# A change to a kernel

A Trainium2 kernel in raw Bass. Each change is traced through the code before it is run; then its result is given, and at the end why.

## The inputs

From the reference program:

~~~python
kernel_name = 'mk_conv_preact_d4_conv_nchw512_r4_4277fc'
~~~

The reference program's inputs, by name, type and shape:

~~~text
x: float32 [16, 128, 56, 56]
L0_conv_v_init: float32 [8, 16, 16]
L0_conv_weight: float32 [128, 1]
L0_conv_bias: float32 [128, 1]
L1_conv_dw_w: float32 [128, 1, 3, 3]
L1_conv_dw_b: float32 [128]
L1_conv_ln_g: float32 [128]
L1_conv_ln_b: float32 [128]
L1_conv_off_w: float32 [128, 288]
L1_conv_off_b: float32 [288]
L1_conv_mask_w: float32 [128, 144]
L1_conv_mask_b: float32 [144]
L1_conv_in_w: float32 [128, 128]
L1_conv_in_b: float32 [128]
L1_conv_out_w: float32 [128, 128]
L1_conv_out_b: float32 [128]
L2_conv_w_qkv: float32 [1536, 128]
L2_conv_window_tokens: float32 [128]
L2_conv_ln_w: float32 [32]
L2_conv_ln_b: float32 [32]
L2_conv_w_qk: float32 [1024, 512]
L2_conv_b_qk: float32 [1024]
L2_conv_w_out: float32 [128, 512]
L2_conv_b_out: float32 [128]
L3_conv_weight: float32 [128, 128, 3, 3]
L3_conv_bias: float32 [128]
L3_conv_mask_weight: float32 [128]
L3_conv_filter: float32 [128, 1]
~~~

## The kernel

This version passes the check below. Parts that the changes do not touch are left out, as marked.

~~~python
from contextlib import ExitStack
import concourse.bass as bass
from concourse import mybir
F32 = mybir.dt.float32
I32 = mybir.dt.int32
ALU = mybir.AluOpType
ACT = mybir.ActivationFunctionType
AX = mybir.AxisListType
N, C, H, W = 16, 128, 56, 56
PIX = H * W
GN_EPS = 1e-5
LN_EPS = 1e-5
# ... lines 13 to 15 left out
G1, P9, CG = 16, 9, 8
ROWS = 8
CHUNKS = H // ROWS
CH = ROWS * W
HALF = W // 2
# ... lines 21 to 23 left out
TY, TX, TR = 8, 14, 7
PT = TY * TX
IMGR, IMGC = TR + 4, T4 + 4
NH, DH, WS = 16, 32, 7
NWY = W // WS
NTOK = WS * WS + 1
PAIRS = NWY * NWY // 2
SLOT = 64
# ... lines 32 to 34 left out
SHIFTS = 5
TAPS = SHIFTS * SHIFTS
RING = 2
OFFS = 3 * P9 * G1
HN = P9 * T4 * G1
N64 = T4 * G1
# ... lines 41 to 51 stand in the diff
class Signal:
    def __init__(self, sem, per, prime):
        self.sem, self.per, self.prime = sem, per, prime
    def after(self, n):
        return n + self.prime
    def at(self, i, k=None):
        return i * self.per + (self.per if k is None else k) + self.prime
class Chain:
    def __init__(self, eng, sem):
        self.eng, self.sem, self.base, self.n = eng, sem, 0, 0
# ... lines 62 to 67 left out
    def step(self, ins):
        self.mark(ins)
        self.settle()
    def mark(self, ins):
        ins.then_inc(self.sem, 1)
# ... lines 73 to 75 left out
def build(nc, a):
    with ExitStack() as ctx:
        def sb(name, shape, dt=F32):
            return ctx.enter_context(nc.sbuf_tensor(name, shape, dt))
        def sem(name):
            return ctx.enter_context(nc.semaphore(name))
        ident = sb("ident", [C, C])[:, :]
        gavg = sb("gavg", [C, C])[:, :]
        posidx = sb("posidx", [C, 2, W])
        pos, idx = posidx[:, 0, :], posidx[:, 1, :]
# ... lines 86 to 92 stand in the diff
        convw = sb("convw", [C, 9, C])
        inb_row = sb("inb_row", [PT, C])
        offb_row = sb("offb_row", [PT, OFFS])
        lnw_row = sb("lnw_row", [C, 2, DH])
        cols = sb("cols", [C, 32])
        b0, dwb, lng, lnb, outb, bout, cb, mw, filt, wtok = (cols[:, k:k + 1] for k in range(10))
        dww = cols[:, 10:19]
# ... lines 100 to 103 left out
        dwbc = cols[:, 30:31]
        w0 = sb("w0", [C, C])
        w0s = sb("w0s", [C, C])
        r0 = sb("r0", [C, N])
        q0 = sb("q0", [C, N])
        b0c = sb("b0c", [C, N])
        mu0 = sb("mu0", [C, 1])
        eps_col = sb("eps_col", [C, 1])
        mvs = sb("mvs", [C, 3, CHUNKS, 6])
        sm = sb("sm", [C, 48])
        near = sb("near", [C, NEAR + 2])
        ones = sb("ones", [C, PT])
        neg1 = sb("neg1", [C, 1])
        stack = sb("stack", [C, SLOT])
        varsel = sb("varsel", [C, CHUNKS, CHUNKS])
        far = sb("far", [1, 1], I32)
        xa = sb("xa", [C, PIX])
        xb = sb("xb", [C, PIX])
        vp = sb("vp", [C, H + 2, W + 2])
        xa_rows = xa[:, :].rearrange("c (a y n) -> c y a n", a=TY, y=TR)
        xa_tile = xa[:, :].rearrange("c (a y b t) -> c y t a b", a=TY, y=TR, t=T4)
# ... lines 125 to 127 left out
        vp_in = vp[:, 1:H + 1, 1:W + 1]
# ... lines 129 to 136 left out
        arena = sb("arena", [C, ARENA])
# ... lines 138 to 145 left out
        cv = carver()
# ... lines 147 to 151 left out
        gm0 = [cv(6) for _ in range(2)]
        u0, wu0 = cv(N), cv(N)
        colT, rowT = cv(3 * C), cv(2 * C)
        aat, bbt, b2, b4 = cv(2 * C), cv(2 * C), cv(2 * C + 1), cv(C + 1)
        vi = cv(L)
        uw, uwp = cv(2), cv(2)
# ... lines 158 to 164 stand in the diff
        y1g = y1.rearrange("c (y t p) -> c y t p", y=TR, t=T4)
        cv = carver(CB_AT)
        om_later = cv(3 * HN)
        hat_later = cv(6 * HN).rearrange("p (a c n) -> p a c n", a=3, c=2)
        kw = [cv(TAPS * N64) for _ in range(2)]
        prod = cv(RING * SHIFTS * T4 * C).rearrange("p (u k n) -> p u k n", u=RING, k=SHIFTS)
        total = cv(2 * T4 * C).rearrange("p (r n) -> p r n", r=2)
        dc = cv(T4 * PT)
        mx1, sx1, rx1 = (sb(f"softmax_{k}", [C, N64])[:, :] for k in ("max", "sum", "over_sum"))
        cv = carver(G_AT)
# ... lines 175 to 177 left out
        cv = carver(CB_AT + 3 * HN)
        my, dist, acc, part, at0 = cv(HN), cv(HN), cv(T4 * C), cv(T4 * C), cv(2 * P9 * T4)
# ... lines 180 to 182 left out
        cv = carver(CB_AT)
# ... lines 184 to 186 left out
        cv = carver(CB_AT + HATS)
# ... lines 188 to 193 left out
        cv = carver(G_AT)
        x1c = cv(PIX)
        var_rows, sd_rows = cv(CH), cv(CH)
        sdt = [cv(CH).rearrange("c (t p) -> c t p", t=T4) for _ in range(4)]
        x1c_tile = x1c.rearrange("c (a y b t) -> c y t a b", a=TY, y=TR, t=T4)
        cv = carver(G_AT)
# ... lines 200 to 204 left out
        cv = carver(G_AT)
# ... lines 206 to 209 left out
        t8s = sb("t8s", [C, 6, 8])
        t8 = [t8s[:, k, :] for k in range(6)]
        cv = carver(G_AT)
        mk = cv(PIX).rearrange("p (h w) -> p h w", h=H)
        axy, rsum, rtmp = cv(2 * W), cv(2 * W), cv(2 * W)
        ps = ctx.enter_context(nc.psum_tensor("ps", [C, 8, 512], F32))
        wfd = nc.dram_tensor("windows_out", (NWY * NWY, NTOK, INNER), F32, kind="Internal").ap()
        signals = []
        def sig(name, per=1, prime=PRIME):
            signals.append(Signal(sem(name), per, prime))
            return signals[-1]
# ... lines 221 to 225 left out
        a_xt = [sig("a_xt0", 16), sig("a_xt1", 16)]
        a_gram = [sig("a_gram0"), sig("a_gram1")]
        a_cols, a_gm, a_var, a_sd = sig("a_cols"), sig("a_gm"), sig("a_var"), sig("a_sd")
        a_dr, a_scaled = sig("a_dr"), sig("a_scaled")
        c_d, c_p = sem("cov_dve"), sem("cov_pe")
        p_d, p_p = sig("pow_dve", POW_D), sig("pow_pe", POW_P)
        p_ls, p_sd = sig("pow_lambda"), sig("pow_sqrt")
        s_w0, s_cen, s_set = sem("w0_ready"), sem("centre_ready"), sem("set_up_done")
        s_zero = sem("image_zeroed")
        x_in, x_out = sig("x_in", 16), sig("x_out", 16 * CHUNKS)
        xb_s = sig("x_moved")
        l0_w, l0_p, l0_e = sig("l0_weights"), sig("l0_psum", CHUNKS), sig("l0_sbuf", CHUNKS)
        gn_st, gn_gm, gn_var, gn_sd, gn_ab = ([sig(f"gn{g}_{k}") for g in range(3)] for k in
                                              ("stats", "group", "var", "sd", "ab"))
# ... lines 240 to 245 stand in the diff
        y1_g = sig("gelu_tiles", TR)
        of_p, of_s = sig("off_psum", 2 * TR), sig("mask_shifted", 2 * TR)
        of_h, mk_e, ht_s = (sig(k, 2 * TR) for k in ("off_read", "mask_exp", "hats"))
        k_z, k_s = sig("taps_zeroed", TR), sig("tap_rows_built", 3 * TR)
        pr_s, pr_u = sig("prod_ready", SHIFTS * TR), sig("prod_used", SHIFTS * TR)
        sum_s, dc_p, dc_s, oo_p, rs_s = (sig(k, TR) for k in ("sum_sbuf", "sum_turned", "dc_sbuf", "out1_psum",
                                                              "res1_added"))
        nf_d, nf_p, nf_s, l1_s = sig("near_sbuf"), sig("near_psum"), sig("far_sbuf"), sig("l1_done")
# ... lines 254 to 256 left out
        l2_z, xw_s = sig("l2_zeroed", 5), sig("xwin", NWY)
        qk_p, qk_a, qk_d = sig("qk_psum", 8 * NWY), sig("qk_sbuf_act", 4 * NWY), sig("qk_sbuf_dve", 4 * NWY)
        s_p, s_s, v_p, v_s, ex_s = (sig(k, PAIRS) for k in ("s_psum", "s_shifted", "v_psum", "v_sbuf", "exps"))
        tr_p, tr_a, tr_d = sig("et_psum", 2 * PAIRS), sig("et_sbuf_act", PAIRS), sig("et_sbuf_dve", PAIRS)
        pv_p, o_s = sig("pv_psum", PAIRS), sig("o_sbuf", PAIRS)
        wf_out = [sig("wf_out0", 16 * PAIRS), sig("wf_out1", 16 * PAIRS)]
        wq_in, tok_in = sig("wqk2_loaded", 16), sig("tok_loaded", 32)
        (tk_v, tk_sd, tk_s, tk_g, gt_p, gt_s, q2_p, q2_s, s2_h, s2_p, s2_m, s2_e, a2_s, a2_p, a2_t) = (
            sig(k) for k in ("tok_var", "tok_sd", "tok_normed", "tok_gelu", "gft_psum", "gft_sbuf", "qk2_psum",
                             "qk2_sbuf", "s2_half", "s2_psum", "s2_shifted", "s2_exp", "a2_sbuf", "a2t_psum",
                             "a2t_sbuf"))
        wfs_in = [sig(f"wfs_loaded{u}", 32 * len(range(u, HALVES, 3))) for u in range(3)]
        ag_p, ag_s = sig("agg_psum", HALVES), sig("agg_sbuf", HALVES)
        y2_p, y2_s = sig("y2_psum", WS), sig("y2_added", WS)
# ... lines 271 to 276 stand in the diff
        def alone(eng):
            eng.sem_inc(s_passed, 1)
        def is_far(eng, n):
            eng.wait_ge(nf_s.sem, nf_s.at(n))
            alone(eng)
# ... lines 282 to 295 left out
        def _(sp):
            loads = [(ident, a["c_mats"][:, 0, :]), (mask16, a["c_mats"][:, 1, :]), (gavg, a["c_mats"][:, 2, :]),
                     (mean128, a["c_mats"][:, 3, :]), (posidx[:, :, :], a["c_pos"]), (cols[:, 0:27], a["cols"]),
# ... lines 299 to 314 left out
            def load_x(n):
                sp.dma_start(y1, a["x"][bass.ds(n, 1)].rearrange("a c n -> c (a n)")).then_inc(x_in.sem, 16)
# ... lines 317 to 328 left out
            def far_rows(n):
                with sp.If(is_far(sp, n)):
                    sp.wait_ge(f_go, 1)
                    sp.dma_start(xa[:, :], a["x"][bass.ds(n, 1)].rearrange("a c n -> c (a n)")).then_inc(f_x, 16)
                    rows_out = a["img_rows"].rearrange("(a y h) x c -> a y (h x c)", a=TY, y=TR)
                    for ty in range(TY):
                        own_tiles = slice(ty * TX, (ty + 1) * TX)
# ... lines 336 to 338 left out
                        sp.dma_start(at0[own_tiles, 0:P9 * T4], a["c_places"][0:1, 0:P9 * T4].rearrange(
                            "a n -> (a n)").partition_broadcast(TX)).then_inc(f_t, 16)
                        sp.dma_start(at0[own_tiles, P9 * T4:], a["c_places"][ty * 2 * TR:ty * 2 * TR + 1, P9 * T4:].rearrange(
                            "a n -> (a n)").partition_broadcast(TX)).then_inc(f_t, 16)
                        sp.dma_start(first_x[own_tiles, :], a["c_places"].rearrange("(b k) n -> b k n", k=2 * T4)[
                            :, 0, P9 * T4 + T4:P9 * T4 + T4 + 1], allow_slow_non_contiguous=True).then_inc(f_t, 16)
# ... lines 345 to 379 left out
            def store(i, k):
                sp.wait_ge(c3_s.sem, c3_s.at(i, k + 1))
                sp.dma_start(a["out"][bass.ds(i, 1), :, k * CH:(k + 1) * CH].rearrange("a c n -> c (a n)"),
                             xb[:, k * CH:(k + 1) * CH]).then_inc(x_out.sem, 16)
            def sample(i, n, last):
                for s in range(PAIRS):
                    windows_out(i, s)
                    if n is not None:
                        if s == XP_AT + TWO + 1:
                            image_columns(n)
                        if s == XP_AT + TWO + 3:
# ... lines 391 to 413 left out
        def _(pool):
# ... lines 415 to 420 left out
            nc.gpsimd.memset(vp[:, :, :], 0.0).then_inc(s_init, 1)
# ... lines 422 to 438 left out
            def zero_windows(i):
                pool.wait_ge(l1_s.sem, l1_s.at(i))
                alone(pool)
                for u in range(2):
                    ins = nc.gpsimd.memset(xwb[u][:, :, NTOK:], 0.0)
                ins.then_inc(l2_z.sem, 1)
                for u in range(2):
                    ins = nc.gpsimd.memset(qk[u][:, :, NWY * NTOK:], 0.0)
                ins.then_inc(l2_z.sem, 1)
                for u in range(2):
                    ins = nc.gpsimd.memset(v_sb[u][:, :, DH:], 1.0)
                ins.then_inc(l2_z.sem, 1)
# ... lines 451 to 458 left out
        def _(pe):
# ... lines 460 to 483 left out
            with pe.Fori(0, L) as j:
# ... lines 485 to 489 left out
                nc.tensor.matmul(ps[:, 0, 0:1], mask16, it[:, 0:1], start=True, stop=True).then_inc(p_p.sem, 1)
# ... lines 491 to 510 left out
                nc.tensor.matmul(ps[:, 5, 0:2], mask16, uwp, start=True, stop=True).then_inc(p_p.sem, 1)
# ... lines 512 to 514 left out
            nc.tensor.matmul(ps[:, 1, 0:1], centre, dwb, start=True, stop=True).then_inc(s_cen, 1)
            pe.wait_ge(s_set, 1)
            def whiten(n, ks):
                if ks[0] == 0:
# ... lines 519 to 522 left out
                for k in ks:
                    if k >= 2:
                        pe.wait_ge(l0_e.sem, l0_e.at(n, k - 1))
                    nc.tensor.matmul(ps[:, 4 + k % 2, 0:CH], w0s[:, :], y1[:, k * CH:(k + 1) * CH], start=True, stop=True
                                     ).then_inc(l0_p.sem, 1)
            def group_mean(i, g, bank):
                pe.wait_ge(gn_st[g].sem, gn_st[g].at(i))
                nc.tensor.matmul(ps[:, bank, 0:2], gavg, sm[:, 10 * g:10 * g + 2], start=True, stop=True
                                 ).then_inc(gn_gm[g].sem, 1)
            def taken(s, n):
                if s == GN0_AT:
# ... lines 534 to 541 stand in the diff
                    pe.wait_ge(ln_y.sem, ln_y.at(n, min(2 * (s - BC_AT) + 2, CHUNKS)))
                elif OFF_AT <= s < OFF_AT + 2:
# ... lines 544 to 553 stand in the diff
                    mm = nc.tensor.matmul(ps[:, bank, 0:CH], weights[:, tap, :],
                                          vp[:, ROWS * k + dy:ROWS * k + dy + ROWS, dx:dx + W],
                                          start=(tap == 0), stop=(tap == P9 - 1))
                return mm
            def project_in(n, k, bank):
                pe.wait_ge(v_t.sem, v_t.at(n, k + 1))
                for t in range(T4):
                    mm = nc.tensor.matmul(ps[0:PT, bank, t * C:(t + 1) * C], sdt[k % 4][:, t, :], inw[:, :],
                                          start=True, stop=True)
                mm.then_inc(xp_p.sem, 1)
            def spread_rows(n, k, bank):
                pe.wait_ge(ln_r.sem, ln_r.at(n))
                nc.tensor.matmul(ps[:, bank, 0:CH], ident[0:CHUNKS, k:k + 1].to_broadcast([CHUNKS, C]),
                                 var_rows[0:CHUNKS, :], start=True, stop=True).then_inc(bc_p.sem, 1)
            def project_bias(t, bank):
                at = slice(32 * (t % 2), 32 * (t % 2) + 1)
# ... lines 570 to 578 stand in the diff
                    project_bias(0, 4)
                    project_tile(n, 0, 2 * (s - OFF_AT), 4).then_inc(of_p.sem, 1)
            def before5(s, n):
                if s == GN0_AT:
                    pe.wait_ge(l0_e.sem, l0_e.at(n))
# ... lines 584 to 595 stand in the diff
                        mm = nc.tensor.matmul(ps[0:CHUNKS, 5, 0:CH], varsel[:, k, :], y1[:, k * CH:(k + 1) * CH],
                                              start=(k == 0), stop=(k == CHUNKS - 1))
                    mm.then_inc(ln_v.sem, 1)
                elif BC_AT <= s < BC_AT + TWO:
                    spread_rows(n, 2 * (s - BC_AT), 5)
                elif OFF_AT <= s < OFF_AT + 2:
                    pe.wait_ge(y1_g.sem, y1_g.at(n, 1))
                    project_bias(1, 5)
                    project_tile(n, 0, 2 * (s - OFF_AT) + 1, 5)
# ... lines 605 to 656 left out
            def windows(i, n):
# ... lines 658 to 680 left out
                for s in range(PAIRS):
# ... lines 682 to 689 left out
                    if n is not None:
                        taken(s - 1, n)
# ... lines 692 to 720 left out
            def sum_taps(n, c, dy):
# ... lines 722 to 725 left out
                for dx in range(SHIFTS):
                    s = dy * SHIFTS + dx
                    half = slice(s % 2 * SLOT, (s % 2 + 1) * SLOT)
                    nc.tensor.matmul(ps[half, 3, :], ident[0:SLOT, 0:SLOT], prod[0:SLOT, ring(c, dy), dx, :],
                                     start=(s < 2), stop=(s >= TAPS - 2), skip_group_check=True)
                    mm = nc.tensor.matmul(ps[half, 4, :], ident[SLOT:PT, SLOT:], prod[SLOT:PT, ring(c, dy), dx, :],
# ... lines 732 to 742 left out
            def project_out(n, c):
                pe.wait_ge(dc_s.sem, dc_s.at(n, c + 1))
                nc.tensor.matmul(ps[:, 5, 0:CH], ident, xa_rows[:, c], start=True, stop=False)
                nc.tensor.matmul(ps[:, 5, 0:CH], outw[:, :], dc, start=False, stop=True).then_inc(oo_p.sem, 1)
            def after_windows(i, q):
# ... lines 748 to 790 left out
                elif 48 <= q < 48 + 3 * CHUNKS:
# ... lines 792 to 795 left out
                    mm = conv_row(k, k % 3, convw, dy)
# ... lines 797 to 856 left out
            def far_sample(n):
                with pe.If(is_far(pe, n)):
                    pe.wait_ge(f_x, 16)
                    for k in range(CHUNKS):
                        nc.tensor.matmul(ps[:, k, 0:CH], w0s[:, :], xa[:, k * CH:(k + 1) * CH], start=True, stop=True
                                         ).then_inc(f_l, 1)
                    with pe.Fori(0, TR) as c:
# ... lines 864 to 869 left out
                        for t in range(T4):
                            mm = nc.tensor.transpose(ps[:, 4, t * PT:(t + 1) * PT], acc[0:PT, t * C:(t + 1) * C],
                                                     ident[0:PT, 0:PT])
                        mm.then_inc(f_p, 1)
                        pe.wait_ge(f_a, c * 3 + 3)
# ... lines 875 to 882 stand in the diff
            sample_tiles(0, None)
            with pe.Fori(0, N - 1) as i:
                last_tiles(i)
                far_sample(i)
                windows(i, i + 1)
# ... lines 888 to 893 left out
        def _(act):
# ... lines 895 to 897 left out
            with act.Fori(0, N // 2) as i:
                for u in range(2):
                    act.wait_ge(a_var.sem, a_var.after(i * 2 + u + 1))
                    nc.scalar.activation(gm0[u][:, 3:4], gm0[u][:, 2:3], ACT.Sqrt, bias=eps_col[:, :], scale=-1.0
# ... lines 902 to 907 left out
            def group_sqrt(i, g):
                o = 10 * g
                act.wait_ge(gn_var[g].sem, gn_var[g].at(i))
                nc.scalar.activation(sm[:, o + 7:o + 8], sm[:, o + 6:o + 7], ACT.Sqrt, bias=eps_col[:, :], scale=-1.0
                                     ).then_inc(gn_sd[g].sem, 1)
            def whitened(n, k):
                act.wait_ge(l0_p.sem, l0_p.at(n, k + 1))
                if k == 0:
                    act.wait_ge(xb_s.sem, xb_s.at(n, 0))
                alone(act)
                nc.scalar.activation(xa[:, k * CH:(k + 1) * CH], ps[:, 4 + k % 2, 0:CH], ACT.Identity,
                                     bias=b0c[:, bass.ds(n, 1)]).then_inc(l0_e.sem, 1)
# ... lines 920 to 931 stand in the diff
                                         ).then_inc(ln_d.sem, 1)
                elif OFF_AT < s <= OFF_AT + 2:
                    if s == OFF_AT + 1:
# ... lines 935 to 953 stand in the diff
                elif s == BC_AT + TWO:
                    act.wait_ge(ln_y.sem, ln_y.at(n))
                    for y in range(TR):
                        nc.scalar.activation(y1g[:, y].rearrange("c t (a b) -> c t a b", a=TY), x1c_tile[:, y], ACT.Gelu,
                                             bias=lnb, scale=lng).then_inc(y1_g.sem, 1)
            def gather(i, b):
# ... lines 960 to 962 left out
                nc.scalar.activation(x7[:, :, 0:1].rearrange("c w s -> c (w s)"), ident[:, 0:NWY], ACT.Identity,
                                     bias=wtok, scale=0.0)
                nc.scalar.activation(x7[:, :, 1:NTOK].rearrange("c w (i j) -> c w i j", i=WS),
                                     xb_win[:, b].rearrange("c i Y j -> c Y i j"),
                                     ACT.Identity, bias=sm[:, 19:20], scale=sm[:, 18:19]).then_inc(xw_s.sem, 1)
# ... lines 968 to 977 left out
            def exps(i, s):
# ... lines 979 to 981 left out
                nc.scalar.activation(e_sb[u][:, :, 0:NTOK], ss.rearrange("p (o j) -> p o j", o=NH), ACT.Exp, scale=SCALE
# ... lines 983 to 1028 left out
            def read_offsets(n, c, half):
# ... lines 1030 to 1034 left out
                offs = ps[0:PT, off_bank(c):off_bank(c) + 2, 0:2 * P9 * G1].rearrange("p t (q g) -> p q t g", g=G1)
                nc.scalar.activation(h[1], offs, ACT.Abs)
                nc.scalar.activation(h[2], offs, ACT.Relu)
                nc.scalar.activation(h[0], offs, ACT.Relu, scale=-1.0).then_inc(of_h.sem, 1)
            def hats(n, c, half):
                h, om = hats_of(n, c, half), offsets_of(c)[0]
                act.wait_ge(of_h.sem, of_h.at(n, 2 * c + half + 1))
                own.step(nc.scalar.activation(by_half(om[0:PT, 0:2 * HN], half), h[1], ACT.Relu, bias=neg1[0:PT, :],
                                              accum_out=near[0:PT, 2 * c + half:2 * c + half + 1]))
                nc.scalar.activation(h[1], h[1], ACT.Copy, scale=-1.0, bias=1.0).then_inc(ht_s.sem, 1)
# ... lines 1045 to 1063 left out
            def sampled(n, c):
                act.wait_ge(oo_p.sem, oo_p.at(n, c + 1))
                nc.scalar.activation(xa_rows[:, c], ps[:, 5, 0:CH].rearrange("c (a n) -> c a n", a=TY), ACT.Identity,
                                     bias=outb).then_inc(rs_s.sem, 1)
            def after_windows(i, q):
                if q == 4:
                    act.wait_ge(tk_v.sem, tk_v.at(i))
                    nc.scalar.activation(t8[2], t8[1], ACT.Sqrt, bias=eps_col[:, :], scale=1.0 / DH).then_inc(tk_sd.sem, 1)
# ... lines 1072 to 1079 left out
                elif q == 13:
                    act.wait_ge(q2_p.sem, q2_p.at(i))
                    for m in range(8):
                        ins = nc.scalar.activation(qk2[:, m, :], ps[:, 2, m * SLOT:(m + 1) * SLOT], ACT.Identity,
                                                   bias=bqk[:, m:m + 1])
                    ins.then_inc(q2_s.sem, 1)
                elif q == 17:
                    act.wait_ge(s2_m.sem, s2_m.at(i))
                    nc.scalar.activation(s2, s2, ACT.Exp, scale=SCALE).then_inc(s2_e.sem, 1)
# ... lines 1089 to 1094 left out
                elif q == 42:
                    act.wait_ge(gn_ab[2].sem, gn_ab[2].at(i))
                    nc.scalar.activation(vp_in, xb_yx, ACT.Identity, bias=sm[:, 29:30], scale=sm[:, 28:29]
                                         ).then_inc(v3_s.sem, 1)
                elif q == 47:
                    act.wait_ge(mk_s.sem, mk_s.at(i))
                    for k in range(CHUNKS):
                        rows = slice(k * ROWS, (k + 1) * ROWS)
                        nc.scalar.activation(vp_in[:, rows, :], mk[:, rows, :], ACT.Relu).then_inc(rl_s.sem, 1)
# ... lines 1104 to 1167 left out
            rest(N - 1)
        @block.vector
        def _(dve):
            V = nc.vector
            own = Chain(dve, d_init)
            own.turn(0, 6)
# ... lines 1174 to 1181 stand in the diff
            own.step(V.tensor_scalar(neg_mw, mw, keep, -1.0, ALU.mult, ALU.mult))
            own.step(V.tensor_scalar(floor1, keep, -2.0, 1.0, ALU.mult, ALU.add))
            own = Chain(dve, d_a)
            with dve.Fori(0, N // 2) as i:
                own.turn(i, DVE_A)
                for u in range(2):
# ... lines 1188 to 1220 left out
            own.step(V.scalar_tensor_tensor(cacc, cacc, 1.0 / (N * PIX), mask16, ALU.mult, ALU.mult))
# ... lines 1222 to 1228 left out
            with dve.Fori(0, L) as j:
# ... lines 1230 to 1258 left out
                V.tensor_tensor(uwm.rearrange("p (a n) -> p a n", a=2),
                                ps[:, 4, 0:2 * C].rearrange("p (a n) -> p a n", a=2),
                                mask16.rearrange("p (a n) -> p a n", a=1).to_broadcast([C, 2, C]), ALU.mult)
# ... lines 1262 to 1291 left out
            V.tensor_copy(dwbc, ps[:, 1, 0:1])
# ... lines 1293 to 1295 left out
            ownp, ownm, ownb, owne = Chain(dve, d_pre), Chain(dve, d_main), Chain(dve, d_blk), Chain(dve, d_end)
            def group_stats(own, i, g):
                o = 10 * g
                alone(dve)
                own.step(V.bn_aggr(sm[:, o + 1:o + 3], mvs[:, g, :, :].rearrange("c k s -> c (k s)")))
                V.scalar_tensor_tensor(sm[:, o:o + 1], sm[:, o + 1:o + 2], sm[:, o + 1:o + 2], sm[:, o + 2:o + 3],
                                       ALU.mult, ALU.add).then_inc(gn_st[g].sem, 1)
            def group_variance(own, i, g, bank):
                o = 10 * g
                dve.wait_ge(gn_gm[g].sem, gn_gm[g].at(i))
                own.step(V.tensor_copy(sm[:, o + 4:o + 6], ps[:, bank, 0:2]))
                own.step(V.scalar_tensor_tensor(sm[:, o + 3:o + 4], sm[:, o + 5:o + 6], sm[:, o + 5:o + 6],
                                                sm[:, o + 4:o + 5], ALU.mult, ALU.subtract))
                V.tensor_scalar(sm[:, o + 6:o + 7], sm[:, o + 3:o + 4], 0.0, None, ALU.min).then_inc(gn_var[g].sem, 1)
            def group_scale(own, i, g):
                o = 10 * g
                dve.wait_ge(gn_sd[g].sem, gn_sd[g].at(i))
                own.step(V.reciprocal(sm[:, o + 8:o + 9], sm[:, o + 7:o + 8]))
                V.tensor_scalar(sm[:, o + 9:o + 10], sm[:, o + 5:o + 6], sm[:, o + 8:o + 9], -1.0, ALU.mult, ALU.mult
                                ).then_inc(gn_ab[g].sem, 1)
            def sample_anywhere(n):
                chunk, rows, pixel = Chain(dve, f_o), Chain(dve, f_oy), Chain(dve, f_ox)
# ... lines 1318 to 1324 left out
                for k in range(CHUNKS):
                    xk = xa[:, k * CH:(k + 1) * CH]
                    V.tensor_scalar(xk, ps[:, k, 0:CH], b0c[:, bass.ds(n, 1)], None, ALU.add)
                V.memset(down[0:PT, :], 0.0).then_inc(f_used, 1)
                with dve.Fori(0, TR) as c:
                    chunk.turn(c, 13)
                    chunk.step(V.memset(acc[0:PT, :], 0.0))
                    dve.sem_inc(f_d, 1)
                    dve.wait_ge(f_p, c * 3 + 1)
                    for t in range(T4):
                        ins = V.tensor_tensor(om[0:PT, :].rearrange("p (q t g) -> p q t g", t=T4, g=G1)[:, :, t, :],
                                              ps[0:PT, t, 0:OFFS].rearrange("p (q g) -> p q g", g=G1),
                                              offb_row[:, :].rearrange("p (q g) -> p q g", g=G1), ALU.add)
                    chunk.step(ins)
                    chunk.step(V.tensor_tensor(om[0:PT, 0:2 * HN].rearrange("p (k g) -> p k g", g=G1),
                                               om[0:PT, 0:2 * HN].rearrange("p (k g) -> p k g", g=G1),
                                               at0[0:PT, :].rearrange("p (k g) -> p k g", g=1).to_broadcast(
                                                   [PT, 2 * P9 * T4, G1]), ALU.add))
# ... lines 1343 to 1345 left out
                    chunk.step(V.tensor_reduce(mx1[0:PT, :], logits.rearrange("p (q n) -> p n q", q=P9), AX.X, ALU.max))
                    chunk.step(V.tensor_tensor(logits.rearrange(by_tap, q=P9), logits.rearrange(by_tap, q=P9),
                                               mx1[0:PT, :].rearrange("p (a n) -> p a n", a=1).to_broadcast(
                                                   [PT, P9, n64]), ALU.subtract))
                    dve.sem_inc(f_d, 1)
                    dve.wait_ge(f_a, c * 3 + 2)
                    chunk.step(V.tensor_reduce(sx1[0:PT, :], logits.rearrange("p (q n) -> p n q", q=P9), AX.X, ALU.add))
                    chunk.step(V.reciprocal(sx1[0:PT, :], sx1[0:PT, :]))
                    chunk.step(V.tensor_tensor(logits.rearrange(by_tap, q=P9), logits.rearrange(by_tap, q=P9),
                                               sx1[0:PT, :].rearrange("p (a n) -> p a n", a=1).to_broadcast(
                                                   [PT, P9, n64]), ALU.mult))
                    chunk.step(V.memset(src_y[0:PT, :], 0.0))
                    alone(dve)
                    with dve.Fori(0, H) as y:
                        cy = c * H + y
                        rows.turn(cy, 7)
                        d, m, one = dist[0:PT, :], my[0:PT, :], float(1)
                        rows.step(V.tensor_scalar(d, om[0:PT, HN:2 * HN], src_y[0:PT, :], None, ALU.subtract))
                        rows.step(V.scalar_tensor_tensor(d, d, -one, d, ALU.mult, ALU.max))
                        rows.step(V.tensor_scalar(d, d, -one, one, ALU.mult, ALU.add))
                        rows.step(V.scalar_tensor_tensor(m, d, 0.0, logits, ALU.max, ALU.mult))
                        rows.step(V.tensor_scalar(src_y[0:PT, :], src_y[0:PT, :], one, None, ALU.add))
                        for xh in range(2):
                            rows.step(V.memset(src_x[0:PT, :], float(xh * HALF)))
                            dve.wait_ge(f_row, (cy * 2 + xh + 1) * 16)
                            alone(dve)
                            with dve.Fori(0, HALF) as xx:
# ... lines 1373 to 1377 left out
                                pixel.step(V.tensor_reduce(mx1[0:PT, :], d.rearrange("p (q n) -> p n q", q=P9), AX.X,
# ... lines 1379 to 1385 left out
                                pixel.step(V.tensor_tensor(acc[0:PT, :], acc[0:PT, :], part[0:PT, :], ALU.add))
# ... lines 1387 to 1390 left out
                    xv = xa[:, :].rearrange("c (a y n) -> c y a n", a=TY, y=TR)[:, bass.ds(c, 1)].rearrange(
                        "c y a n -> c (y a) n")
                    ins = V.scalar_tensor_tensor(xv, ps[:, 5, 0:CH].rearrange("c (a n) -> c a n", a=TY), outb, xv,
                                                 ALU.add, ALU.add)
                    chunk.step(ins)
                for ch in (chunk, rows, pixel):
                    ch.end()
                for k in range(CHUNKS):
                    ins = V.bn_stats(mvs[:, 1, k, :], xa_rows[:, k])
                ins.then_inc(f_o, 1)
# ... lines 1401 to 1404 left out
            def per_pixel(v):
                return v[0:PT, :].rearrange("p (a n) -> p a n", a=1).to_broadcast([PT, P9, N64])
            def logits_of(c):
                return offsets_of(c)[0][0:PT, 2 * HN:]
            def shift_mask(n, c, half):
                dve.wait_ge(of_p.sem, of_p.at(n, 2 * c + half + 1))
                dve.wait_ge(k_s.sem, k_s.at(n, 3 * c))
                in_psum = ps[0:PT, off_bank(c):off_bank(c) + 2, 2 * P9 * G1:OFFS]
# ... lines 1413 to 1415 left out
                V.tensor_tensor(logits_of(c).rearrange("p (q t g) -> p q t g", t=T4, g=G1)[:, :, 2 * half:2 * half + 2, :],
                                in_psum.rearrange("p t (q g) -> p q t g", g=G1),
                                mx.rearrange("p (a t g) -> p a t g", a=1, t=2).to_broadcast([PT, P9, 2, G1]), ALU.subtract
                                ).then_inc(of_s.sem, 1)
            def sum_mask(n, c):
                logits = logits_of(c)
                dve.wait_ge(mk_e.sem, mk_e.at(n, 2 * c + 2))
                ownm.step(V.tensor_reduce(sx1[0:PT, :], logits.rearrange("p (q n) -> p n q", q=P9), AX.X, ALU.add))
                ownm.mark(V.reciprocal(rx1[0:PT, :], sx1[0:PT, :]))
            def norm_mask(n, c):
                logits = logits_of(c)
                ownm.settle()
                ownm.mark(V.tensor_tensor(logits.rearrange(by_tap, q=P9), logits.rearrange(by_tap, q=P9),
# ... lines 1429 to 1436 left out
            def by_row(n, c, bb):
                tt, hat = offsets_of(c)
                if bb:
                    dve.wait_ge(k_s.sem, k_s.at(n, 3 * c + bb))
                else:
                    ownm.settle()
                ownm.step(V.tensor_tensor(tt[0:PT, :].rearrange("p (a n) -> p a n", a=3), hat[0:PT, :, 0, :],
                                          hat[0:PT, bb, 1:2, :].to_broadcast([PT, 3, HN]), ALU.mult))
                if bb == 0:
                    dve.wait_ge(k_z.sem, k_z.at(n, c + 1))
                for aa in range(3):
                    k5 = kw[c % 2][0:PT, :].rearrange("p (y x n) -> p x y n", y=5, x=5)[:, aa:aa + 3, bb:bb + 3, :]
                    ins = V.tensor_tensor(k5, k5, tt[0:PT, aa * HN:(aa + 1) * HN].rearrange(
                        "p (x y n) -> p x y n", x=3, y=3), ALU.add)
                    if aa == 2:
                        ins.then_inc(k_s.sem, 1)
                    else:
                        ownm.step(ins)
            def multiply(n, c, dy):
# ... lines 1456 to 1462 left out
                around = img[0:PT, c + dy:c + dy + 1, :, :].rearrange("p y x c -> p (y x c)")
                for_taps = bass.AP(around.tensor, around.offset, [list(around.ap[0]), [C, SHIFTS], [CG, N64], [1, CG]])
# ... lines 1465 to 1476 left out
            def before_first(s, n):
                if s < 2:
                    if s == 0:
                        ownp.turn(n, DVE_PRE)
                    for k in (range(0, 4) if s == 0 else range(4, CHUNKS)):
                        dve.wait_ge(l0_e.sem, l0_e.at(n, k + 1))
                        ins = V.bn_stats(mvs[:, 0, k, :], xa[:, k * CH:(k + 1) * CH])
                    ownp.mark(ins)
                    if s == 1:
                        ownp.settle()
                        group_stats(ownp, n, 0)
                elif s == GN0_AT + 1:
                    group_variance(ownp, n, 0, 5)
                elif XP_AT < s <= XP_AT + TWO:
                    for k in range(2 * (s - 1 - XP_AT), min(2 * (s - XP_AT), TR)):
# ... lines 1492 to 1496 left out
                elif BC_AT < s <= BC_AT + TWO:
                    for k in range(2 * (s - 1 - BC_AT), min(2 * (s - BC_AT), CHUNKS)):
                        dve.wait_ge(bc_p.sem, bc_p.at(n, k + 1))
                        xk = x1c[:, k * CH:(k + 1) * CH]
                        V.tensor_tensor(xk, xk, ps[:, 5 - k % 2, 0:CH], ALU.mult).then_inc(ln_y.sem, 1)
                elif OFF_AT < s <= OFF_AT + 2:
                    if s == OFF_AT + 1:
# ... lines 1504 to 1510 stand in the diff
                    dve.wait_ge(ln_d.sem, ln_d.at(n))
                    V.reciprocal(var_rows[0:CHUNKS, :], sd_rows[0:CHUNKS, :]).then_inc(ln_r.sem, 1)
                elif s == OFF_AT + 3:
                    sum_mask(n, 0)
# ... lines 1515 to 1521 stand in the diff
                if b >= 2:
                    dve.wait_ge(s_p.sem, s_p.at(i, 4 * (b - 1)))
                V.tensor_copy(qk[b % 2][:, m, 0:NWY * NTOK], ps[:, 4, 0:NWY * NTOK]).then_inc(qk_d.sem, 1)
            def shift(i, s):
                u = s % 2
                dve.wait_ge(s_p.sem, s_p.at(i, s + 1))
# ... lines 1528 to 1546 left out
            def windows(i, n):
                ownb.turn(i, DVE_BLK)
# ... lines 1549 to 1555 left out
                V.tensor_copy(xb[:, :], xa[:, :]).then_inc(xb_s.sem, 1)
# ... lines 1557 to 1580 left out
            def after_windows(i, q):
                if q == 3:
                    owne.turn(i, DVE_END)
# ... lines 1584 to 1626 left out
                elif q == 43:
                    dve.wait_ge(v3_s.sem, v3_s.at(i))
                    owne.mark(V.tensor_reduce(rsum[:, 0:W], vp_in, AX.X, ALU.add))
                elif q == 44:
                    owne.step(V.tensor_tensor(mk[:, 0:28], vp_in[:, 0:28], vp_in[:, 28:56], ALU.add))
                    owne.step(V.tensor_tensor(mk[:, 28:42], mk[:, 0:14], mk[:, 14:28], ALU.add))
                    owne.step(V.tensor_tensor(mk[:, 42:49], mk[:, 28:35], mk[:, 35:42], ALU.add))
                    owne.step(V.tensor_reduce(rsum[:, W:], mk[:, 42:49].rearrange("c h w -> c w h"), AX.X, ALU.add))
                    V.tensor_reduce(sm[:, 34:35], rsum[:, 0:W], AX.X, ALU.add)
                    two = "p (a n) -> p a n"
                    owne.step(V.tensor_tensor(rtmp.rearrange(two, a=2), rsum.rearrange(two, a=2),
                                              idx.rearrange(two, a=1).to_broadcast([C, 2, W]), ALU.mult))
                    owne.step(V.tensor_reduce(sm[:, 32:34], rtmp.rearrange(two, a=2), AX.X, ALU.add))
                    owne.step(V.tensor_scalar(sm[:, 34:35], sm[:, 34:35], 1e-9, None, ALU.max))
                    owne.step(V.reciprocal(sm[:, 34:35], sm[:, 34:35]))
                    owne.step(V.tensor_scalar(sm[:, 32:34], sm[:, 32:34], sm[:, 34:35], 1.0, ALU.mult, ALU.max))
                    owne.step(V.tensor_scalar(sm[:, 32:34], sm[:, 32:34], float(H), None, ALU.min))
                    owne.step(V.tensor_scalar(sm[:, 32:34], sm[:, 32:34], MAGIC, None, ALU.add))
                    owne.step(V.tensor_scalar(sm[:, 32:34], sm[:, 32:34], MAGIC, None, ALU.subtract))
                    owne.step(V.tensor_scalar(sm[:, 32:34], sm[:, 32:34], 2.0 / (H - 1), -1.0 - 2.0 / (H - 1), ALU.mult,
                                              ALU.add))
                    V.tensor_scalar(axy[:, 0:W], pos, sm[:, 32:33], None, ALU.subtract)
                    owne.step(V.tensor_scalar(axy[:, W:], pos, sm[:, 33:34], None, ALU.subtract))
                    owne.step(V.scalar_tensor_tensor(axy, axy, -1.0, axy, ALU.mult, ALU.max))
                    V.tensor_scalar(axy[:, 0:W], axy[:, 0:W], neg_mw, 1.0, ALU.mult, ALU.add)
                    owne.mark(V.tensor_scalar(axy[:, W:], axy[:, W:], neg_mw, None, ALU.mult))
                elif q == 45:
                    owne.settle()
                    owne.mark(V.tensor_tensor(mk, axy[:, 0:W].rearrange("p (n a) -> p n a", a=1).to_broadcast([C, H, W]),
                                              axy[:, W:].rearrange("p (a n) -> p a n", a=1).to_broadcast([C, H, W]), ALU.add))
                elif q == 46:
                    owne.settle()
                    V.scalar_tensor_tensor(mk, mk, floor1, vp_in, ALU.max, ALU.mult).then_inc(mk_s.sem, 1)
                elif 51 <= q < 51 + 3 * CHUNKS and (q - 51) % 3 == 0:
                    k = (q - 51) // 3
                    dve.wait_ge(c3_p.sem, c3_p.at(i, k + 1))
                    xk = xb[:, k * CH:(k + 1) * CH]
                    V.scalar_tensor_tensor(xk, ps[:, k % 3, 0:CH], cb, xk, ALU.add, ALU.add).then_inc(c3_s.sem, 1)
            def sample_tiles(n, i):
                dve.wait_ge(cp_img.sem, cp_img.at(n))
                alone(dve)
                for c in range(TR):
                    ahead = c + 1 < TR
# ... lines 1670 to 1676 stand in the diff
                        if ahead and dy in (0, 2):
                            shift_mask(n, c + 1, dy // 2)
                        if c and dy == 3:
                            sampled_stats(ownm, n, c - 1)
                        if not ahead and dy == 0:
                            V.tensor_reduce(near[0:PT, NEAR:NEAR + 1], near[0:PT, 0:NEAR], AX.X, ALU.add).then_inc(nf_d.sem, 1)
# ... lines 1683 to 1690 left out
                        elif ahead and dy == 3:
                            rows_by_mask(n, c + 1)
                            by_row(n, c + 1, 0)
                        elif ahead and dy == 4:
                            by_row(n, c + 1, 1)
# ... lines 1696 to 1713 left out
            for ch in (ownp, ownm, ownb, owne):
                ch.end()
def kernel(**inputs):
# ... lines 1717 to 1724 left out
    off = g["L1_conv_off_w"].reshape(C, G1, P9, 2).transpose(0, 3, 2, 1).reshape(C, 2 * P9 * G1)
    offb = g["L1_conv_off_b"].reshape(G1, P9, 2).transpose(2, 1, 0).reshape(-1)
    msk = g["L1_conv_mask_w"].reshape(C, G1, P9).transpose(0, 2, 1).reshape(C, P9 * G1)
    mskb = g["L1_conv_mask_b"].reshape(G1, P9).T.reshape(-1)
# ... lines 1729 to 1733 left out
    p, q, t = np.arange(PP)[:, None, None], np.arange(P9)[None, :, None], np.arange(T4)[None, None, :]
    places = np.stack([p % 2 * HALF + q // 3 - 1 + t, p // 2 + q % 3 - 1 + 0 * t], 1)
    arrays = {
# ... lines 1737 to 1739 left out
        "c_pos": np.broadcast_to(np.stack([np.linspace(-1, 1, H), np.arange(1, H + 1)])[None], (C, 2, W)).astype(f),
        "c_places": places.reshape(PP, 2 * P9 * T4).astype(f),
# ... lines 1742 to 1762 left out
    return r.results[0]["out_x"].reshape(N, C, H, W)
~~~

## The check

Each version is built for the chip and then run in the instruction-level simulator with its race detector on. The run must end, and the outputs must be finite and agree with the reference within bounds. A version can fail by a data race, a semaphore race, a deadlock, NaN or inf, wrong values, a read of memory that it has not written, or a refusal by the build. The simulator fills memory that was never written with NaN and refuses most reads of bytes that still belong to an earlier tile.

## Change 1, to the kernel above

~~~diff
--- before.py
+++ after.py
@@ -41,11 +41,14 @@
 HALVES = 2 * WS
 NEAR = 2 * TR
 POW_D, POW_P = 9, 9
+GN0_AT, V1_AT, XP_AT, VAR_AT, BC_AT, OFF_AT = 2, 3, 8, 18, 20, 25
+TWO = (CHUNKS + 1) // 2
+DW_AT, DW_OPS = 5, 3
+DW_BLOCKS = (CHUNKS + 1) // 2
+CT_AT = {12: (0, 1), 13: (2, 3), 15: (4, 5), 17: (6,)}
 DVE_A, DVE_COV, DVE_POW = 20, 12, 22
 ACT_MAIN = 14
-DVE_PRE, DVE_MAIN, DVE_BLK, DVE_END = 6, 112, 69, 46
-GN0_AT, XP_AT, DW_AT, VAR_AT, BC_AT, OFF_AT = 2, 4, 8, 16, 18, 24
-TWO = (CHUNKS + 1) // 2
+DVE_PRE, DVE_MAIN, DVE_BLK, DVE_END = 6 + 8 * DW_BLOCKS, 112, 69, 46
 MAGIC = 12582912.0
 TINY = 1e-37
 PRIME = 1
@@ -86,7 +89,7 @@
         inw = sb("inw", [C, C])
         outw = sb("outw", [C, C])
         offw = sb("offw", [C, OFFS])
-        dwc = sb("dwc", [C, P9, C])
+        centre = sb("centre", [C, C])[:, :]
         wqk = sb("wqk", [C, 2 * INNER])
         wv = sb("wv", [C, INNER])
         wout = sb("wout", [C, 4, C])
@@ -158,7 +161,7 @@
         ubw, uwm = cv(2 * C), cv(2 * C)
         smat, w0row = cv(C), cv(C)
         it = cv(24)
-        mask16, mean128, centre = cv(C), cv(C), cv(C)
+        mask16, mean128 = cv(C), cv(C)
         qmu = cv(N)
         img = arena[:, 0:IMG].rearrange("p (y x c) -> p y x c", y=IMGR, x=IMGC)
         y1 = arena[:, Y1_AT:Y1_AT + PIX]
@@ -240,6 +243,7 @@
         v1_in, v_t = sig("v1_in", CHUNKS), sig("v1_tiles", TR)
         xp_p, xp_s = sig("xproj_psum", TR), sig("xproj_sbuf", TR)
         cp_col, cp_img = sig("columns_copied", 2 * TY * 16), sig("rows_copied", 2 * 16)
+        dw_d = sig("dw_taps", DW_BLOCKS)
         dw_p, dw_s = sig("dw_psum", CHUNKS), sig("dw_sbuf", CHUNKS)
         ln_v, ln_d, ln_r = sig("ln_var"), sig("ln_sd"), sig("ln_rows")
         bc_p, ln_y = sig("rows_psum", CHUNKS), sig("ln_normed", CHUNKS)
@@ -271,6 +275,8 @@
         v3_s, mk_s, rl_s = sig("v3"), sig("masked"), sig("relu", CHUNKS)
         c3_p, c3_s = sig("conv_psum", CHUNKS), sig("conv_added", CHUNKS)
         block = ctx.enter_context(nc.Block())
+        def dw_block(b):
+            return range(2 * b, min(2 * b + 2, CHUNKS))
         WEIGHTS = 18 * 16
         INITS = 9
         FAR_IN = 4 * TY * 16
@@ -534,8 +540,8 @@
                     pe.wait_ge(gn_var[0].sem, gn_var[0].at(n))
                 elif XP_AT <= s < XP_AT + TWO:
                     pe.wait_ge(xp_s.sem, xp_s.at(n, min(2 * (s - XP_AT) + 2, TR)))
-                elif DW_AT <= s < DW_AT + CHUNKS:
-                    pe.wait_ge(dw_s.sem, dw_s.at(n, s - DW_AT + 1))
+                elif s in CT_AT:
+                    pe.wait_ge(dw_s.sem, dw_s.at(n, CT_AT[s][-1] + 1))
                 elif s == VAR_AT:
                     pe.wait_ge(ln_d.sem, ln_d.at(n))
                 elif BC_AT <= s < BC_AT + TWO:
@@ -544,10 +550,11 @@
                     pe.wait_ge(of_h.sem, of_h.at(n, s - OFF_AT + 1))
                     pe.wait_ge(of_s.sem, of_s.at(n, s - OFF_AT + 1))
             def in_bank5(s):
-                return (s in (GN0_AT, VAR_AT) or 0 <= s - XP_AT < TWO or 0 <= s - DW_AT < CHUNKS or 0 <= s - BC_AT < TWO
+                return (s in (GN0_AT, VAR_AT) or 0 <= s - XP_AT < TWO or s in CT_AT or 0 <= s - BC_AT < TWO
                         or 0 <= s - OFF_AT < 2)
             def in_bank4(s):
-                return 0 <= s - XP_AT < TWO - 1 or 0 <= s - BC_AT < TWO - 1 or 0 <= s - OFF_AT < 2
+                return (0 <= s - XP_AT < TWO - 1 or s in CT_AT and len(CT_AT[s]) == 2 or 0 <= s - BC_AT < TWO - 1
+                        or 0 <= s - OFF_AT < 2)
             def conv_row(k, bank, weights, dy):
                 for dx in range(3):
                     tap = 3 * dy + dx
@@ -570,9 +577,15 @@
                 nc.tensor.matmul(ps[0:PT, bank, 0:OFFS], ones[at, :], offb_row[at, :], start=True, stop=False)
             def project_tile(n, c, t, bank):
                 return nc.tensor.matmul(ps[0:PT, bank, 0:OFFS], y1g[:, c, t], offw[:, :], start=False, stop=True)
+            def centred(n, k, bank):
+                pe.wait_ge(dw_d.sem, dw_d.at(n, k // 2 + 1))
+                nc.tensor.matmul(ps[:, bank, 0:CH], centre, x1c[:, k * CH:(k + 1) * CH], start=True, stop=True
+                                 ).then_inc(dw_p.sem, 1)
             def before4(s, n):
                 if XP_AT <= s < XP_AT + TWO:
                     project_in(n, 2 * (s - XP_AT) + 1, 4)
+                elif s in CT_AT:
+                    centred(n, CT_AT[s][1], 4)
                 elif BC_AT <= s < BC_AT + TWO:
                     spread_rows(n, 2 * (s - BC_AT) + 1, 4)
                 else:
@@ -584,12 +597,8 @@
                     group_mean(n, 0, 5)
                 elif XP_AT <= s < XP_AT + TWO:
                     project_in(n, 2 * (s - XP_AT), 5)
-                elif DW_AT <= s < DW_AT + CHUNKS:
-                    k = s - DW_AT
-                    pe.wait_ge(v1_in.sem, v1_in.at(n, min(k + 2, CHUNKS)))
-                    for dy in range(3):
-                        mm = conv_row(k, 5, dwc, dy)
-                    mm.then_inc(dw_p.sem, 1)
+                elif s in CT_AT:
+                    centred(n, CT_AT[s][0], 5)
                 elif s == VAR_AT:
                     pe.wait_ge(dw_s.sem, dw_s.at(n))
                     for k in range(CHUNKS):
@@ -875,8 +884,8 @@
                         nc.tensor.matmul(ps[:, 5, 0:CH], outw[:, :], dc, start=True, stop=True).then_inc(f_p, 1)
             whiten(0, range(CHUNKS))
             for s in range(PAIRS):
+                taken(s - 1, 0)
                 if in_bank5(s):
-                    taken(s - 1, 0)
                     before5(s, 0)
                 if in_bank4(s):
                     before4(s, 0)
@@ -920,12 +929,12 @@
             def before_first(s, n):
                 if s == GN0_AT + 1:
                     group_sqrt(n, 0)
-                elif DW_AT < s <= DW_AT + CHUNKS:
-                    k = s - 1 - DW_AT
-                    act.wait_ge(dw_p.sem, dw_p.at(n, k + 1))
-                    nc.scalar.activation(x1c[:, k * CH:(k + 1) * CH], ps[:, 5, 0:CH], ACT.Identity, bias=dwbc)
-                    nc.scalar.activation(y1[:, k * CH:(k + 1) * CH], ps[:, 5, 0:CH], ACT.Square, bias=dwbc
-                                         ).then_inc(dw_s.sem, 1)
+                elif s - 1 in CT_AT:
+                    for k in CT_AT[s - 1]:
+                        act.wait_ge(dw_p.sem, dw_p.at(n, k + 1))
+                        nc.scalar.activation(x1c[:, k * CH:(k + 1) * CH], ps[:, 5 - k % 2, 0:CH], ACT.Identity, bias=dwbc)
+                        nc.scalar.activation(y1[:, k * CH:(k + 1) * CH], ps[:, 5 - k % 2, 0:CH], ACT.Square, bias=dwbc
+                                             ).then_inc(dw_s.sem, 1)
                 elif s == VAR_AT + 1:
                     act.wait_ge(ln_v.sem, ln_v.at(n))
                     nc.scalar.activation(sd_rows[0:CHUNKS, :], ps[0:CHUNKS, 5, 0:CH], ACT.Sqrt, bias=eps_col[0:CHUNKS, :]
@@ -935,19 +944,19 @@
                         own.turn(n, ACT_MAIN)
                     read_offsets(n, 0, s - 1 - OFF_AT)
             def before_last(s, n):
-                if XP_AT - 1 <= s < XP_AT - 1 + TWO:
-                    if s == XP_AT - 1:
+                if V1_AT <= s < V1_AT + TWO:
+                    if s == V1_AT:
                         act.wait_ge(gn_ab[0].sem, gn_ab[0].at(n))
+                    for k in range(2 * (s - V1_AT), min(2 * (s - V1_AT) + 2, CHUNKS)):
+                        rows = slice(k * ROWS, (k + 1) * ROWS)
+                        nc.scalar.activation(vp_in[:, rows, :], xa[:, k * CH:(k + 1) * CH].rearrange("c (h w) -> c h w", w=W),
+                                             ACT.Identity, bias=sm[:, 9:10], scale=sm[:, 8:9]).then_inc(v1_in.sem, 1)
+                elif XP_AT - 1 <= s < XP_AT - 1 + TWO:
                     for k in range(2 * (s - (XP_AT - 1)), min(2 * (s - (XP_AT - 1)) + 2, TR)):
                         if k >= 4:
                             act.wait_ge(xp_p.sem, xp_p.at(n, k - 3))
                         nc.scalar.activation(sdt[k % 4].rearrange("c t (a b) -> c t a b", a=TY), xa_tile[:, k], ACT.Identity,
                                              bias=sm[:, 9:10], scale=sm[:, 8:9]).then_inc(v_t.sem, 1)
-                elif XP_AT - 1 + TWO <= s < XP_AT - 1 + 2 * TWO:
-                    for k in range(2 * (s - (XP_AT - 1 + TWO)), min(2 * (s - (XP_AT - 1 + TWO)) + 2, CHUNKS)):
-                        rows = slice(k * ROWS, (k + 1) * ROWS)
-                        nc.scalar.activation(vp_in[:, rows, :], xa[:, k * CH:(k + 1) * CH].rearrange("c (h w) -> c h w", w=W),
-                                             ACT.Identity, bias=sm[:, 9:10], scale=sm[:, 8:9]).then_inc(v1_in.sem, 1)
                 elif OFF_AT < s <= OFF_AT + 2:
                     exp_mask(n, 0, s - 1 - OFF_AT)
                     hats(n, 0, s - 1 - OFF_AT)
@@ -1174,8 +1183,6 @@
             dve.wait_ge(s_init, INITS)
             dve.wait_ge(s_w, WEIGHTS + 16)
             own.step(V.tensor_tensor(centre, ident, mean128, ALU.subtract))
-            for tap in range(P9):
-                V.tensor_scalar(dwc[:, tap, :], centre, dww[:, tap:tap + 1], None, ALU.mult)
             V.tensor_tensor(stack[:, :], ident[:, 0:SLOT], ident[:, SLOT:], ALU.add)
             V.memset(varsel[:, :, :].rearrange("p a b -> p (a b)")[:, 0:CHUNKS * CHUNKS:CHUNKS + 1], 1.0 / C)
             own.step(V.tensor_scalar(keep, filt, 1.0, None, ALU.is_equal))
@@ -1504,7 +1511,25 @@
                         ownm.turn(n, DVE_MAIN)
                         dve.wait_ge(y1_g.sem, y1_g.at(n))
                     shift_mask(n, 0, s - 1 - OFF_AT)
+            def depthwise(n, j):
+                b, tap = j // P9, j % P9
+                ks = dw_block(b)
+                dy, dx = tap // 3, tap % 3
+                acc = x1c[:, ks[0] * CH:(ks[-1] + 1) * CH].rearrange("c (h w) -> c h w", w=W)
+                around = vp[:, ROWS * ks[0] + dy:ROWS * (ks[-1] + 1) + dy, dx:dx + W]
+                if tap == 0:
+                    dve.wait_ge(v1_in.sem, v1_in.at(n, min(ks[-1] + 2, CHUNKS)))
+                    ownp.step(V.tensor_scalar(acc, around, dww[:, tap:tap + 1], None, ALU.mult))
+                    return
+                ins = V.scalar_tensor_tensor(acc, around, dww[:, tap:tap + 1], acc, ALU.mult, ALU.add)
+                if tap == P9 - 1:
+                    ins.then_inc(dw_d.sem, 1)
+                else:
+                    ownp.step(ins)
             def before_last(s, n):
+                if DW_AT <= s:
+                    for j in range(DW_OPS * (s - DW_AT), min(DW_OPS * (s - DW_AT + 1), P9 * DW_BLOCKS)):
+                        depthwise(n, j)
                 if s == GN0_AT + 1:
                     group_scale(ownp, n, 0)
                 elif s == VAR_AT + 1:
@@ -1515,7 +1540,7 @@
                     norm_mask(n, 0)
                 elif s == OFF_AT + 4:
                     rows_by_mask(n, 0)
-                elif OFF_AT + 5 <= s < OFF_AT + 8:
+                elif OFF_AT + 5 <= s < OFF_AT + 7:
                     by_row(n, 0, s - (OFF_AT + 5))
             def queries_keys(i, b, m):
                 dve.wait_ge(qk_p.sem, qk_p.at(i, 8 * b + m + 1))
@@ -1670,7 +1695,7 @@
                     for dy in range(SHIFTS):
                         s = c * SHIFTS + dy
                         multiply(n, c, dy)
-                        if c and dy == 0:
+                        if dy == 0:
                             by_row(n, c, 2)
                         if i is not None:
                             after_windows(i, 2 * s)
~~~

### Trace

1. The diff in order.
- Constants: V1_AT=3, XP_AT=8, VAR_AT=18, BC_AT=20, OFF_AT=25; DW_AT=5 with DW_OPS=3, DW_BLOCKS=4, CT_AT; DVE_PRE becomes 6+8*4=38.
- `dwc` goes and `centre` becomes its own tensor, out of the carved arena.
- New signal `dw_d`, per=4; `dw_block`.
- PE: `taken`, `in_bank5`, `in_bank4`, `centred`, `before4` and `before5` use CT_AT, banks 5 and 4; the prologue's `taken` is unconditional.
- ACT: reads banks 5-k%2 into x1c and y1; v1 writes of `vp_in` move to s=3..6.
- DVE: `dwc` build removed, `depthwise` added; `by_row(n,0,2)` moves from the pre-stage into `sample_tiles`.

2. The arithmetic. Before, the sum over channel c was centre[c,m]*dww[c,tap]*vp[c]. Now x1c holds the sum over taps of dww[c,tap]*vp[c], and `matmul(..., centre, x1c...)` applies centre. The two are the same up to rounding. The bias `dwbc` still comes from centre times dwb, and `matmul(ps[:, 1, 0:1], centre, dwb...)` reads the renamed tensor after its single DVE write. Nine taps per block, j//9 and j%9, all covered: tap 0 overwrites x1c, so nothing unwritten is read.

3. Shapes. Block 0: ks=(0,1), acc is 896 elements = 16x56; around is rows dy..16+dy, 16x56. Block 2: ks=(4,5), rows 32+dy..48+dy. Block 3: ks=(6), rows 48+dy..56+dy, at most 58, the height of vp. All agree. Operands are fp32 SBUF with a `[P,1]` scalar; all start at partition 0, so the Vector page's differing-quadrant hazard does not arise. acc in and out are the same elements in the same order. Two tensor inputs give no 2-port mode, so no half-split overlap.

4. Inputs of the depthwise. Block 0 needs padded rows 0..17, image rows to 16, chunk 2: `min(ks[-1] + 2, CHUNKS)`=3. Block 2 waits for 7 and block 3 for 7. ACT supplies chunks 0,1 at s=3, 2,3 at s=4, 4,5 at s=5, 6 at s=6. DVE first waits at s=5. ACT at s=3 waits `gn_ab[0]`, made by DVE `group_scale` at before_last s=3, ahead of DVE s=5. No cycle. The vp border comes from the Pool memset, covered by the DVE wait on `s_init, INITS`.

5. Same-engine chain. The Vector page says that program order does not make a read after write safe. Taps 0..7 use `ownp.step`, which marks and settles, so tap t+1 sees tap t. Tap 8 increments dw_d, and the next block is disjoint. Count: two marks at s=0,1, one bn_aggr, two in the variance, one in the scale = 6; plus 8*4=32, giving 38. This equals DVE_PRE; block 3 has nine taps too. Closed by `6 + 8 * DW_BLOCKS`.

6. Slots. Three ops per slot: s=5 does j=0..2, s=7 ends block 0, s=10 block 1, s=13 block 2, s=16 block 3 (j=33..35). At s=17 the range is (36,36), empty; at s=31 it is empty also. PE: s=12 centres k=0,1 after dw_d 1; s=13 k=2,3 after 2; s=15 k=4,5 after 3; s=17 k=6 after 4. Each k//2+1 matches, and each block is finished in an earlier slot. DVE never waits on these inside the taps.

7. PSUM. k even goes to bank 5 through `CT_AT[s][0]`, odd to bank 4 through `CT_AT[s][1]`; ACT reads 5-k%2. dw_p rises in k order as before5 precedes before4 in the prologue. Reuse: at s=13 `taken(12)` waits dw_s 2. At s=14 `taken(13)` waits dw_s 4, before s=15 writes. Would the old prologue have skipped it, as s=14 uses neither bank? Yes, and the unconditional `taken(s - 1, 0)` is what closes that. In `windows`, `taken(s - 1, n)` stands under `if n is not None`. Its placement against the query and key matmuls in bank 4 is left out; XP and BC use bank 4 in the same slots form. Single k=6: `len(CT_AT[s]) == 2` keeps bank 4 out at s=17. VAR at s=18 waits `dw_s.at(n)`.

8. Extra prologue waits: taken(-1) matches no branch. taken(26) at s=27 waits of_h and of_s 2, which ACT and DVE produce at before_first(27) from matmuls PE already issued. No cycle.

9. x1c reuse. DVE now writes x1c at s=5, where ACT wrote it later. Could the previous sample's mk, on the same G_AT bytes, still be read by ACT (ReLU, q=47)? DVE's `c3_p` waits follow the PE convolution of those rectified rows, so DVE has observed the ReLU reads. ACT's in-place x1c write follows dw_p, that is, PE's read of that chunk. y1 squares come after l0_p, hence after PE's whitening reads. The sdt buffers are carved after x1c, so they are disjoint.

10. vp reuse. ACT writes vp at s=3, after `gn_ab[0]`, which follows DVE's c3_p waits in the preceding tiles, so the old conv reads are over. The later ACT write at q=42 follows ACT's dw_p waits, hence dw_d, hence DVE's depthwise reads. The removed PE wait on v1_in went with PE's removed vp read.

11. Remaining slots. XP 8..11 with v_t at s=7..10; VAR 18, sqrt and reciprocal at 19; BC 20..23; GELU at 24 after `ln_y.at(n)`; OFF 25,26; sum 28, mask 29, `by_row` 0 and 1 at s=30 and 31, inside 32 slots. SP's image columns and rows move to s=13 and 15, after xp_s is complete at s=12.

12. The moved `by_row(n,0,2)`. It adds into y rows 2..4 of kw. Does `multiply(n,0,0)` need them? It uses y row 0, written by bb=0. dy=2 is the first row to need bb=2, and the call sits after multiply dy=0. The chain count for ownm is unchanged, as the steps only move after the same `turn`. `shift_mask(n,1,0)` waits k_s 3, and `by_row` precedes it in the same iteration. Tile c>=1 already follows exactly this order, so the generic waits for a row fit; the body of multiply's waits is left out.

13. Lifetime of tile 0's offset and hat buffers. `shift_mask(n,0)` is preceded by a wait on y1_g, which suggests that they share G_AT with x1c. The buffers of `after_windows` lie there too. DVE's own work at q=3 onward comes later in its queue than `by_row`. Would SP's token loads overtake it? The wait guarding them is in left-out lines; a wait on k_s 3 would still hold, while one on an earlier event would race. This cannot be settled from the printed lines.

14. Space: 4608 bytes of dwc leave and 512 of centre arrive. One semaphore is added; `sig` primes it through the list.

15. Weighing: the new accumulation, counts, bank handover and reuse all close. The riskiest new access is DVE's early write of x1c at s=5, closed by its `c3_p` waits; next comes the delayed `by_row(n,0,2)`, whose order against `shift_mask` closes but whose order against hidden loads stays open. The forecast is a pass, with a data race as the main alternative.

Verdict before the run: it passes the check (chance of passing: 79 in 100).

### Result

The version passed the check. It also gave the right result on a Trainium2 chip.

## Why change 1 passed

A near version failed with a data race:

~~~text
PsumBankConflict: PSUM bank conflict (core 0): PE WRITE(ps) and the earlier Activation READ(ps) both use PSUM bank 5, partitions 0-31, and nothing orders them: the earlier instruction is Activation instruction #60 and engine PE is only synchronized with Activation instructions through #58.
Prior Instruction I-11473 : ACT Activation out=[dt.float32@arena_set+12160:[[36032, 128], [1, 448]]] in=[dt.float32@ps_set+2560:[[4096, 128], [1, 448]], dt.float32@cols_set+30:[[32, 128], [1, 1]], 1, 0] func=ActivationFunctionType.Square  update:S[dw_sbuf]++1
[cut]
~~~

From that version to this one:

~~~diff
--- before.py
+++ after.py
@@ -42,5 +42,5 @@
 NEAR = 2 * TR
 POW_D, POW_P = 9, 9
-GN0_AT, V1_AT, XP_AT, VAR_AT, BC_AT, OFF_AT = 2, 3, 8, 18, 20, 26
+GN0_AT, V1_AT, XP_AT, VAR_AT, BC_AT, OFF_AT = 2, 3, 8, 18, 20, 25
 TWO = (CHUNKS + 1) // 2
 DW_AT, DW_OPS = 5, 3
@@ -885,6 +885,6 @@
             whiten(0, range(CHUNKS))
             for s in range(PAIRS):
+                taken(s - 1, 0)
                 if in_bank5(s):
-                    taken(s - 1, 0)
                     before5(s, 0)
                 if in_bank4(s):
@@ -1541,6 +1541,6 @@
                 elif s == OFF_AT + 4:
                     rows_by_mask(n, 0)
-                elif s == OFF_AT + 5:
-                    by_row(n, 0, 0)
+                elif OFF_AT + 5 <= s < OFF_AT + 7:
+                    by_row(n, 0, s - (OFF_AT + 5))
             def queries_keys(i, b, m):
                 dve.wait_ge(qk_p.sem, qk_p.at(i, 8 * b + m + 1))
@@ -1696,7 +1696,5 @@
                         s = c * SHIFTS + dy
                         multiply(n, c, dy)
-                        if c == 0 and dy < 2:
-                            by_row(n, 0, 1 + dy)
-                        elif dy == 0:
+                        if dy == 0:
                             by_row(n, c, 2)
                         if i is not None:
~~~

The easiest place to break was the hand-over of PSUM banks in PE's prologue. `CT_AT` fills slots 12, 13, 15 and 17, so slots 14 and 16 use neither bank. Before the write at s=15, only `taken(13)` waits for `dw_s` to cover chunks 2 and 3, and it is issued at s=14.

The near version called `taken(s - 1, 0)` only under `if in_bank5(s):`. There s=14 skips it, s=15 calls `taken(14)`, which matches no branch, and `centred(n, 4, 5)` writes bank 5. The `dw_d` wait does not help, since DVE's taps never wait for these ACT reads.

The message fits. PE is synchronized through Activation #58, likely chunk 1's Square. Activation #60 is the Square updating `dw_sbuf`. Its input offset 2560 is 5*512, bank 5, so it is likely chunk 2's. The PE write is not named beyond the bank; it is likely chunk 4's.

The unconditional `taken(s - 1, 0)` restores the wait at s=14, and likewise `taken(15)` at s=16 before chunk 6. The deciding rule comes from the message, and the PSUM page agrees: two engines on one bank and quadrant must be ordered. The other differing hunks move `OFF_AT` and `by_row` and do not touch this pair.

The trace in hindsight. The forecast was right. Step 7 decided it: it asked whether the old prologue skipped the wait at s=14 and closed that with the unconditional `taken(s - 1, 0)`, the very line the near version lacks. It left out the same gap at s=16, closed by the same line. Step 15 ranked the early x1c write as riskiest, although the near run broke at the bank hand-over. Steps 7, 12 and 13 partly rested on left-out lines: the placement in `windows`, the waits in `multiply`, and SP's guard on tile 0's buffers. The checker's pass settles those doubts for the orders it checks; the chip run adds only a right result.

To carry over. When per-slot work that shares a PSUM bank is rescheduled with idle slots between, check that the wait for each slot's reader is still issued when the next slot uses no bank.
